# Attention stage: chunks, fold and normalisation reorganised around pairs of query tiles

A Trainium2 kernel in raw Bass, reviewed for correctness before it was run.

## The reference

~~~python
import numpy as np
import jax
import jax.numpy as jnp
def _softmax(x, axis=-1):
    return jax.nn.softmax(x, axis=axis)
def _gelu(x):
    return jax.nn.gelu(x, approximate=True)
def _silu(x):
    return jax.nn.silu(x)
def _sigmoid(x):
    return jax.nn.sigmoid(x)
def _layernorm(x, axis=-1, eps=1e-05):
    m = jnp.mean(x, axis=axis, keepdims=True)
    v = jnp.var(x, axis=axis, keepdims=True)
    return (x - m) / jnp.sqrt(v + eps)
def _scatter_add(tgt, idx, src, axis=0):
    return tgt.at[idx].add(src)
def _segment_sum(src, seg, n):
    return jax.ops.segment_sum(src, seg, n)
kernel_name = 'mk_prb_d1_jaxref_r4_553093'
def setup_inputs(seed: int=0):
    np.random.seed(seed)
    _w = jnp.asarray
    def _L0_attn_setup():
        import jax, jax.numpy as jnp
        import numpy as np
        B, N, D_IN, D_OUT, H = (2, 512, 256, 256, 16)
        HEAD_DIM = D_OUT // H
        key = jax.random.key(seed)
        ks = jax.random.split(key, 8)
        s = 0.02
        return {'x': jax.random.normal(ks[0], (B, N, D_IN), dtype=jnp.float32), 'Wq': jax.random.normal(ks[1], (D_IN, D_OUT), dtype=jnp.float32) * s, 'Wk': jax.random.normal(ks[2], (D_IN, D_OUT), dtype=jnp.float32) * s, 'Wv': jax.random.normal(ks[3], (D_IN, D_OUT), dtype=jnp.float32) * s, 'Wo': jax.random.normal(ks[4], (D_OUT, D_OUT), dtype=jnp.float32) * s, 'bo': jnp.zeros((D_OUT,), dtype=jnp.float32), 'w': jax.random.uniform(ks[5], (H,), dtype=jnp.float32), 'v': jax.random.uniform(ks[6], (H,), dtype=jnp.float32)}
    _L0_attn_in = _L0_attn_setup()
    def _L0_ffn_setup():
        import jax, jax.numpy as jnp
        import numpy as np
        E = 8
        TOPK = 2
        SCALE = 2.0
        key = jax.random.key(seed)
        ks = jax.random.split(key, 12)
        B, S, D, F, R = (2, 128, 256, 1024, 16)
        w = lambda k, shp: jax.random.normal(k, shp, dtype=jnp.float32) * 0.02
        return {'hidden_states': jax.random.normal(ks[0], (B, S, D), dtype=jnp.float32), 'gate_w': w(ks[1], (E, D)), 'w_gate': w(ks[2], (F, D)), 'w_up': w(ks[3], (F, D)), 'w_down': w(ks[4], (D, F)), 'A1': w(ks[5], (E, R, D)), 'B1': w(ks[6], (E, F, R)), 'A3': w(ks[7], (E, R, D)), 'B3': w(ks[8], (E, F, R)), 'A2': w(ks[9], (E, R, F)), 'B2': w(ks[10], (E, D, R))}
    _L0_ffn_in = _L0_ffn_setup()
    _d = {'L0_attn_x': _L0_attn_in['x'], 'L0_attn_Wq': _L0_attn_in['Wq'], 'L0_attn_Wk': _L0_attn_in['Wk'], 'L0_attn_Wv': _L0_attn_in['Wv'], 'L0_attn_Wo': _L0_attn_in['Wo'], 'L0_attn_bo': _L0_attn_in['bo'], 'L0_attn_w': _L0_attn_in['w'], 'L0_attn_v': _L0_attn_in['v'], 'L0_ffn_gate_w': _L0_ffn_in['gate_w'], 'L0_ffn_w_gate': _L0_ffn_in['w_gate'], 'L0_ffn_w_up': _L0_ffn_in['w_up'], 'L0_ffn_w_down': _L0_ffn_in['w_down'], 'L0_ffn_A1': _L0_ffn_in['A1'], 'L0_ffn_B1': _L0_ffn_in['B1'], 'L0_ffn_A3': _L0_ffn_in['A3'], 'L0_ffn_B3': _L0_ffn_in['B3'], 'L0_ffn_A2': _L0_ffn_in['A2'], 'L0_ffn_B2': _L0_ffn_in['B2']}
    _x0 = _d['L0_attn_x']
    _d['L0_attn_x'] = jax.random.normal(jax.random.fold_in(jax.random.key(seed), 1), (4, 2048, 256), dtype=_x0.dtype)
    del _x0
    return _d
def reference(L0_attn_x, L0_attn_Wq, L0_attn_Wk, L0_attn_Wv, L0_attn_Wo, L0_attn_bo, L0_attn_w, L0_attn_v, L0_ffn_gate_w, L0_ffn_w_gate, L0_ffn_w_up, L0_ffn_w_down, L0_ffn_A1, L0_ffn_B1, L0_ffn_A3, L0_ffn_B3, L0_ffn_A2, L0_ffn_B2):
    def _L0_attn_ref(x, Wq, Wk, Wv, Wo, bo, w, v):
        import jax, jax.numpy as jnp
        import numpy as np
        B, N, D_IN, D_OUT, H = (2, 512, 256, 256, 16)
        HEAD_DIM = D_OUT // H
        b, n, _ = x.shape
        h = w.shape[0]
        hd = Wq.shape[1] // h
        def proj(W):
            return (x @ W).reshape(b, n, h, hd).transpose(0, 2, 1, 3)
        q, k, val = (proj(Wq), proj(Wk), proj(Wv))
        pos = jnp.arange(n)
        R = jnp.abs(pos[:, None] - pos[None, :]).astype(x.dtype)
        wv = w[:, None, None]
        vv = v[:, None, None]
        R_hat = (1.0 + jnp.exp(vv)) / (1.0 + jnp.exp(vv - wv * R))
        scores = jax.nn.relu(jnp.einsum('bhqd,bhkd->bhqk', q, k)) * R_hat[None]
        causal = jnp.triu(jnp.ones((n, n), dtype=bool), k=1)
        scores = jnp.where(causal[None, None], -jnp.inf, scores)
        attn = jax.nn.softmax(scores / np.sqrt(hd).astype(x.dtype), axis=-1)
        ctx = jnp.einsum('bhqk,bhkd->bhqd', attn, val)
        ctx = ctx.transpose(0, 2, 1, 3).reshape(b, n, h * hd)
        return ctx @ Wo + bo
    def _L0_ffn_ref(hidden_states, gate_w, w_gate, w_up, w_down, A1, B1, A3, B3, A2, B2):
        import jax, jax.numpy as jnp
        import numpy as np
        E = 8
        TOPK = 2
        SCALE = 2.0
        B, S, D = hidden_states.shape
        x = hidden_states.reshape(-1, D)
        N = x.shape[0]
        probs = jax.nn.softmax(x @ gate_w.T, axis=-1)
        vals, idx = jax.lax.top_k(probs, TOPK)
        rw = vals / jnp.sum(vals, axis=-1, keepdims=True)
        weight = jnp.zeros((N, E), x.dtype).at[jnp.arange(N)[:, None], idx].add(rw)
        common_w1 = x @ w_gate.T
        common_w3 = x @ w_up.T
        d1 = jnp.einsum('enr,efr->enf', jnp.einsum('nd,erd->enr', x, A1), B1) * SCALE
        d3 = jnp.einsum('enr,efr->enf', jnp.einsum('nd,erd->enr', x, A3), B3) * SCALE
        act = jax.nn.silu(common_w1[None] + d1) * (common_w3[None] + d3)
        out = jnp.einsum('ne,enf->nf', weight, act) @ w_down.T
        z = jnp.einsum('enf,erf->enr', act, A2)
        out = out + jnp.einsum('ne,enr,edr->nd', weight, z, B2) * SCALE
        return out.reshape(B, S, D)
    x = L0_attn_x
    xn = _layernorm(x, axis=-1)
    x = x + _L0_attn_ref(xn, L0_attn_Wq, L0_attn_Wk, L0_attn_Wv, L0_attn_Wo, L0_attn_bo, L0_attn_w, L0_attn_v) + _L0_ffn_ref(xn, L0_ffn_gate_w, L0_ffn_w_gate, L0_ffn_w_up, L0_ffn_w_down, L0_ffn_A1, L0_ffn_B1, L0_ffn_A3, L0_ffn_B3, L0_ffn_A2, L0_ffn_B2)
    return x
_drawn_inputs = setup_inputs
def setup_inputs(seed=0):
    import zlib
    import numpy as np
    out = dict(_drawn_inputs(seed))
    spreads = {'L0_attn_bo': (0.0, 2.0)}
    factors = {'L0_attn_Wq': 8.0,
     'L0_attn_Wk': 8.0,
     'L0_attn_Wv': 8.0,
     'L0_attn_Wo': 8.0,
     'L0_attn_w': 8.0,
     'L0_attn_v': 8.0,
     'L0_ffn_gate_w': 8.0,
     'L0_ffn_A1': 8.0,
     'L0_ffn_B1': 8.0,
     'L0_ffn_A3': 8.0,
     'L0_ffn_B3': 8.0,
     'L0_ffn_A2': 8.0,
     'L0_ffn_B2': 8.0}
    for name, (base, spread) in spreads.items():
        noise = np.random.default_rng([zlib.crc32(name.encode()), seed]).standard_normal(out[name].shape)
        drawn = base * np.exp(spread * noise) if base else spread * noise
        out[name] = jnp.asarray(drawn.astype(out[name].dtype))
    for name, factor in factors.items():
        out[name] = (out[name] * factor).astype(out[name].dtype)
    return out
~~~

## The kernel before

This version passed the check below.

Parts that the change does not touch are left out, as marked.

~~~python
import concourse.bass as bass
from concourse import mybir
from contextlib import ExitStack
F32 = mybir.dt.float32
BF16 = mybir.dt.bfloat16
F16 = mybir.dt.float16
U32 = mybir.dt.uint32
ALU = mybir.AluOpType
ACT = mybir.ActivationFunctionType
P = 128
B, N, D = 4, 2048, 256
H, HD = 16, 16
F, E, R = 1024, 8, 16
ER = E * R
EPS = 1e-5
LORA_SCALE = 2.0
DT = D // P
FT = F // P
G = 512
GT = G // P
GB = N // G
TT = B * N // P
UW = 2 * ER + E
NP = 3
QK_STORES = 2 * DT * NP
PIECES = ["xT0", "xT1", "logits", "u0", "u1", "q0", "q1", "mask0", "mask1", "weight0", "weight1", "k0", "k1", "v0", "v1"]
NPC = len(PIECES)
JOBS = [(0, 0)] + [job for f in range(1, FT) for job in ((f, 0), (f - 1, 1))] + [(FT - 1, 1)]
NJ = len(JOBS)
JOB_AT = {job: n for n, job in enumerate(JOBS)}
NG1 = B * GB
def ffn_and_projections(nc, x, wq, wk, wv, bo, x_cols, wg, wu, b1, b3, wd, a2, b2, q_parts, k_parts, v_dram, y_dram, ident):
    ctx = ExitStack()
    with ctx:
        def sb(name, shape, dt=F32):
            return ctx.enter_context(nc.sbuf_tensor(name, shape, dt))
        def sem(name):
            return ctx.enter_context(nc.semaphore(name))
# ... lines 39 to 75 left out
        ps = ctx.enter_context(nc.psum_tensor("ps", [P, 8, G], F32))
# ... lines 77 to 102 left out
        def _(sp):
            def load_x(g):
                sp.dma_start(x_sb[:], x_rows[bass.ds(g, 1)].rearrange("a p t d -> (a p) t d")).then_inc(x_in, 16)
            def store_prepared(g, i):
                for m in range(2 * DT):
# ... lines 108 to 110 left out
                    for a in range(NP):
                        sp.dma_start(dst[heads, a, :, bass.ds(g * G, G)], parts[:, m, a, :]).then_inc(qk_stored, 16)
                sp.wait_ge(piece_out, g * NPC + NPC)
                sp.dma_start(v_rows[bass.ds(g, 1)].rearrange("a p t d -> (a p) t d"), v_sb[:]).then_inc(v_stored, 16)
            def prepare(g, i):
                load_x(0)
# ... lines 117 to 119 left out
            def work(g, i, prepares, loads):
# ... lines 121 to 125 left out
                sp.wait_ge(y_done, g * 2 + 4)
                sp.dma_start(y_rows[bass.ds(g, 1)].rearrange("a p t d -> (a p) t d"), y_sb[i][:]).then_inc(y_stored, 16)
            sp.dma_start(bo_sb[:], bo.rearrange("(a n) -> a n", a=1).to_broadcast([P, D])).then_inc(bo_in, 16)
            all_groups(sp, prepare, work)
            sp.wait_ge(qk_stored, 16 * QK_STORES * NG1 + 16)
# ... lines 131 to 133 left out
        def _(pool):
            nc.gpsimd.memset(ident[:], 0.0).then_inc(ident_step, 1)
            pool.wait_ge(ident_step, 1)
            nc.gpsimd.affine_select(out=ident[:], in_=ident[:], compare_op=ALU.not_equal, fill=1.0, base=0,
                                    pattern=[[-1, P]], channel_multiplier=1).then_inc(consts, 1)
            nc.gpsimd.iota(expert_of[:], pattern=[[1, E], [0, R]], base=0, channel_multiplier=0,
                           allow_small_or_imprecise_dtypes=True).then_inc(consts, 1)
            nc.gpsimd.memset(eps_col[:], EPS).then_inc(consts, 1)
            for free, n in ((y_stored, 32), (qk_stored, 16), (v_stored, 16), (y_done, 2), (act_done, NJ), (silu_w_done, NJ), (lora_done, 1), (zm_done, 2)):
                pool.sem_inc(free, n)
            def work(g, i, prepares, loads):
                for n, (f, s) in enumerate(JOBS):
                    pool.wait_ge(act_done, g * NJ + NJ + n - 2)
                    pool.wait_ge(silu_done, g * NJ + n + 1)
                    nc.gpsimd.tensor_tensor(silu_w[:, n % 3, :], silu[:, n % 3, :], weightT[i][:, s, :], ALU.mult).then_inc(silu_w_done, 1)
                    if s == 1 and f >= 1:
                        sum_slots(g, f - 1)
                sum_slots(g, FT - 1)
            def sum_slots(g, f):
                pool.wait_ge(act_done, g * NJ + NJ + JOB_AT[f, 1] + 1)
                pool.wait_ge(y_done, g * 2 + 2)
                nc.gpsimd.tensor_tensor(both[:, f, :], act[:, 0, f, :], act[:, 1, f, :], ALU.add).then_inc(both_done, 1)
            all_groups(pool, lambda g, i: None, work)
        @block.scalar
        def _(act_e):
            for dst, src in weight_loads:
                act_e.dma_start(dst, src).then_inc(weights_in, 16)
            act_e.wait_ge(consts, 3)
            copy = lambda dst, src: nc.scalar.activation(dst, src, ACT.Copy)
            def std_dev(g):
                act_e.wait_ge(stats_done, g + 1)
                nc.scalar.activation(std[:], mean_var[:, :, 1], ACT.Sqrt, bias=eps_col[:]).then_inc(std_done, 1)
            def piece(g, i, k):
# ... lines 167 to 169 left out
                if name == "q0":
                    act_e.wait_ge(dl_done, g + 1)
                    nc.scalar.activation(edl[:], dlogit[:], ACT.Exp).then_inc(edl_done, 1)
                if name == "v0":
                    act_e.wait_ge(v_stored, g * 16 + 16)
                if what in ("q", "k"):
                    m = t + (DT if what == "k" else 0)
                    if m >= 2:
                        act_e.wait_ge(rest_done, g * (2 * DT) + m - 1)
                if name == "u0":
                    act_e.wait_ge(lora_done, g + 1)
                act_e.wait_ge(piece_psum, g * NPC + k + 1)
                if what == "xT":
                    last = copy(xnT[i][:, t, :], bank)
# ... lines 184 to 200 left out
            def work(g, i, prepares, loads):
                if prepares:
                    std_dev(g + 1)
                for n, (f, s) in enumerate(JOBS):
                    act_e.wait_ge(silu_w_done, g * NJ + NJ + n - 2)
                    act_e.wait_ge(h_psum, g * NJ + n + 1)
                    nc.scalar.activation(silu[:, n % 3, :], ps[:, 2 * (f % 3), :], ACT.Silu).then_inc(silu_done, 1)
                    if prepares and n >= 1:
                        piece(g + 1, 1 - i, n - 1)
            all_groups(act_e, prepare, work)
        @block.vector
        def _(dve):
            dve.wait_ge(weights_in, 16 * len(weight_loads))
            for w in (b1_sb, b3_sb, b2_sb):
                nc.vector.tensor_scalar(w[:], w[:], LORA_SCALE, None, ALU.mult).then_inc(scaled, 1)
            dve.wait_ge(bo_in, 16)
            dve.wait_ge(consts, 3)
            def layer_norm(g, i):
# ... lines 219 to 226 left out
                dve.wait_ge(std_done, g + 1)
                nc.vector.reciprocal(rstd[:], std[:]).then_inc(rstd_done, 1)
                dve.wait_ge(rstd_done, g + 1)
                for t in range(GT):
                    last = nc.vector.tensor_scalar(xn[:, t, :], x_sb[:, t, :], mean_var[:, t, 0:1], rstd[:, t:t + 1], ALU.subtract, ALU.mult)
                last.then_inc(xn_done, 1)
            def start_y(g, i):
                dve.wait_ge(y_stored, g * 16 + 16)
                nc.vector.tensor_tensor(y_sb[i][:], x_sb[:], bo_sb[:].unsqueeze(1).to_broadcast([P, GT, D]), ALU.add).then_inc(x_used, 1)
            def split(g, m, out):
                if m == 0:
# ... lines 238 to 246 left out
            def experts(g):
                for t in range(GT):
                    nc.vector.max(top[:, t, :], logits[:, t, :]).then_inc(top_done, 1)
                dve.wait_ge(top_done, g * GT + GT)
                nc.vector.tensor_tensor(dlogit[:], top[:, :, 1], top[:, :, 0], ALU.subtract).then_inc(dl_done, 1)
# ... lines 252 to 262 left out
            def weights(g):
                dve.wait_ge(edl_done, g + 1)
                nc.vector.tensor_scalar(den[:], edl[:], 1.0, None, ALU.add).then_inc(den_done, 1)
                dve.wait_ge(den_done, g + 1)
                nc.vector.reciprocal(rw[:, 0, :], den[:]).then_inc(rw0_done, 1)
                dve.wait_ge(rw0_done, g + 1)
                nc.vector.tensor_tensor(rw[:, 1, :], edl[:], rw[:, 0, :], ALU.mult).then_inc(rw_done, 1)
                dve.wait_ge(rw_done, g + 1)
                nc.vector.tensor_copy(weight[:].rearrange("p s t c -> p (s t) c"),
                                      rw[:].rearrange("p s t -> p (s t)").unsqueeze(2).to_broadcast([P, 2 * GT, P])).then_inc(weight_done, 1)
            def masked(g, i):
                dve.wait_ge(piece_out, g * NPC + PIECES.index("mask1") + 1)
# ... lines 275 to 291 left out
            def work(g, i, prepares, loads):
                if prepares:
                    layer_norm(g + 1, 1 - i)
                for n, (f, s) in enumerate(JOBS):
                    if prepares and n == 5:
                        dve.wait_ge(piece_out, (g + 1) * NPC + PIECES.index("logits") + 1)
                    dve.wait_ge(silu_w_done, g * NJ + NJ + n + 1)
                    nc.vector.tensor_tensor(act[:, s, f, :], ps[:, 2 * (f % 3) + 1, :], silu_w[:, n % 3, :], ALU.mult).then_inc(act_done, 1)
                    if prepares and n in steps:
                        steps[n](g + 1, 1 - i)
                for s, z in enumerate((z_a, z_b)):
                    dve.wait_ge(z_psum, g * 2 + s + 1)
                    nc.vector.tensor_tensor(z[:], ps[:, 4 + s, :], maskT[i][:, s, :], ALU.mult).then_inc(zm_done, 1)
                dve.wait_ge(zm_done, g * 2 + 4)
                nc.vector.tensor_tensor(zT[:], z_a[:], z_b[:], ALU.add).then_inc(z_done, 1)
                for k in range(2):
                    dve.wait_ge(y_psum, g * 2 + k + 1)
                    y = y_sb[i][:, 2 * k:2 * k + 2, :].rearrange("p t d -> p (t d)")
                    nc.vector.tensor_tensor(y, ps[:, 6 + k, :], y, ALU.add).then_inc(y_done, 1)
            all_groups(dve, prepare, work)
        @block.tensor
        def _(pe):
            mm = nc.tensor.matmul
            pe.wait_ge(weights_in, 16 * len(weight_loads))
            pe.wait_ge(scaled, 3)
            pe.wait_ge(consts, 3)
            def piece(g, i, k, first=False):
                name = PIECES[k]
                what, t = name[:-1], int(name[-1]) if name[-1].isdigit() else 0
# ... lines 321 to 338 left out
                elif what in ("mask", "weight"):
                    pe.wait_ge(mask_done if what == "mask" else weight_done, g + 1)
                    src = mask if what == "mask" else weight
                    for n in range(GT):
# ... lines 343 to 352 left out
            def work(g, i, prepares, loads):
                pe.wait_ge(lora_done, g + 2)
                for n, (f, s) in enumerate(JOBS):
# ... lines 356 to 368 left out
                    else:
                        pe.wait_ge(act_done, g * NJ + NJ + JOB_AT[f, 0] + 1)
                        for b, out, a in ((b1_sb, gate, 0), (b3_sb, up, 1)):
                            last = mm(out, b[:, cols], loraT[i][:, 1, a, :], start=False, stop=True, skip_group_check=True)
                    last.then_inc(h_psum, 1)
                    if prepares and n >= 1:
                        piece(g + 1, 1 - i, n - 1)
                pe.wait_ge(act_done, g * NJ + NJ + JOB_AT[FT - 3, 1] + 1)
                for s in range(2):
                    for f in range(FT):
                        if f >= FT - 2:
                            pe.wait_ge(act_done, g * NJ + NJ + JOB_AT[f, s] + 1)
                        last = mm(ps[:, 4 + s, :], a2_sb[:, f, :], act[:, s, f, :], start=(f == 0), stop=(f == FT - 1))
                    last.then_inc(z_psum, 1)
                if prepares:
                    pe.wait_ge(piece_out, (g + 1) * NPC + NPC)
                pe.wait_ge(both_done, g * FT + FT)
                for n in range(GT):
                    out, tile = ps[:, 6 + n // 2, (n % 2) * D:(n % 2 + 1) * D], slice(n * P, (n + 1) * P)
                    for f in range(FT):
                        mm(out, both[:, f, tile], wd_sb[:, f, :], start=(f == 0), stop=False)
                    if n == 0:
                        pe.wait_ge(z_done, g + 1)
                    last = mm(out, zT[:, tile], b2_sb[:], start=False, stop=True)
                    if n % 2:
                        last.then_inc(y_psum, 1)
            all_groups(pe, prepare, work)
QT = N // P
SLOT = 1024
CHUNK = 512
CB = CHUNK // P
QW = 32
ROWS = 8 * HD
MASKED = -1e30
SM_SCALE = 1.0 / HD ** 0.5
TABLE = P - 1 + N
OG = G // P
def attention(nc, q_parts, k_parts, v_dram, table, w, v, v_all, ident):
    ctx = ExitStack()
    with ctx:
        def sb(name, shape, dt=F32):
            return ctx.enter_context(nc.sbuf_tensor(name, shape, dt))
        def sem(name):
            return ctx.enter_context(nc.semaphore(name))
        DC = N // P
# ... lines 414 to 416 left out
        NROW = 8
        hide = sb("hide", [P, P])
        w_neg, v_bc, ev1 = sb("w_neg", [P, H]), sb("v_bc", [P, H]), sb("ev1", [P, H])
        qx = [sb(f"qx{j}", [P, N], BF16) for j in range(B)]
        kx = [sb(f"kx{j}", [P, N], BF16) for j in range(B)]
        vx = [sb(f"vx{j}", [P, QT, QW]) for j in range(B)]
        none = sb("none", [P, P], BF16)
        rows = [sb(f"rows{i}", [P, N]) for i in range(NROW)]
        factors = rows[0][:, 0:H * DC].rearrange("p (h c) -> p h c", h=H)
        dist = rows[1][:, 0:DC]
        top = sb("row_max", [P, 8])
        unused = sb("unused", [P, 8])
        probs = [sb(f"probs{i}", [P, CHUNK]) for i in range(4)]
        o_parts = [sb(f"o_parts{i}", [P, G]) for i in range(2)]
        fold = sb("fold", [P, QW])
        inv = sb("inv", [P, 2, OG])
        ps = ctx.enter_context(nc.psum_tensor("ps_attn", [P, 8, G], F32))
        const_step, consts, wv_in, wv_done, ev_done = (sem(n) for n in ("const_step", "a_consts", "wv_in", "wv_done", "ev_done"))
        decay_done, factor_step, table_stored = sem("decay_done"), sem("factor_step"), sem("table_stored")
        factor_in, factor_taken, spare_stored = sem("factor_in"), sem("factor_taken"), sem("spare_stored")
        qk_in = [sem(f"qk_in{j}") for j in range(B)]
        v_in, vx_done = sem("v_in"), sem("vx_done")
        s_psum, scaled = sem("s_psum"), sem("s_scaled")
        row_done, diag_done = sem("row_done"), sem("diag_done")
        t_psum, probs_done = sem("t_psum"), sem("probs_done")
        pv_done = sem("pv_done")
        o_done, f_psum = sem("o_done"), sem("f_psum")
        inv_done, normed = sem("inv_done"), sem("normed")
        tiles = [jt for b in range(0, B, 2) for i in range(QT) for jt in ((b, QT - 1 - i), (b + 1, i))]
        slots, chunks = [], []
        for n, (j, t) in enumerate(tiles):
            keys = (t + 1) * P
            slots += [(n, k, min(SLOT, keys - k)) for k in range(0, keys, SLOT)]
            chunks += [(n, kb, min(CB, t + 1 - kb)) for kb in range(0, t + 1, CB)]
        NT, NS, NC, NG = len(tiles), len(slots), len(chunks), len(tiles) // OG
        assert NS % 2 == 0 and NC % 4 == 0 and NT % 2 == 0 and NG % 2 == 0
        slots_of = [[c for c, s in enumerate(slots) if s[0] == n] for n in range(NT)]
        chunks_of = [[c for c, s in enumerate(chunks) if s[0] == n] for n in range(NT)]
        last_chunk = [chunks_of[n][-1] for n in range(NT)]
        last_of = [max(n for n in range(NT) if tiles[n][0] == j) for j in range(B)]
        first_of = [min(n for n in range(NT) if tiles[n][0] == j) for j in range(B)]
        tile_of = lambda c: c // NS * NT + slots[c % NS][0]
        ends_tile = lambda c: tile_of(c + 1) != tile_of(c)
        end_slot = lambda n: n // NT * NS + slots_of[n % NT][-1]
        first_key_block = lambda c: c // NS * sum(kn for _, _, kn in slots) // P + sum(kn for _, _, kn in slots[:c % NS]) // P
        LAG_O, LAG_F = 3, 4
        LAG_P = 2
        evac_after = {min(last_chunk[OG * g + OG - 1] + LAG_O, NC - 1): g for g in range(NG)}
        fold_after = {min(last_chunk[OG * g + OG - 1] + LAG_F, NC - 1): g for g in range(NG)}
        LEAD = 18
        AHEAD = next(c for c in range(NS) if first_key_block(c) > LEAD)
        slots_after, made, t_blocks = [[] for _ in range(NC + 1)], AHEAD, 0
        norm_before = {}
        for k in range(NC + 1):
            tile = chunks[k][0] if k < NC else NT
            while made < NS + AHEAD and (made <= end_slot(tile) + 1 or k == NC
                                         or first_key_block(made) <= t_blocks + LEAD and tile_of(made - 2) - NROW < tile):
                slots_after[k].append(made)
                made += 1
            t_blocks += chunks[k][2] if k < NC else 0
            g = fold_after.get(k - 1 - LAG_P)
            if g is not None and g < NG - 1:
                norm_before.setdefault(min(max(made, end_slot(chunks[k - 1][0]) + 2), NS + AHEAD), []).append(g)
        norm_before.setdefault(NS + AHEAD, []).append(NG - 1)
        LOADS = 5
        credits = [(s_psum, NS), (scaled, 2), (t_psum, NC), (probs_done, 2), (pv_done, NC), (f_psum, 2), (normed, 2)]
        assert len(probs) == 4
        block = ctx.enter_context(nc.Block())
        @block.sync
        def _(sp):
            sp.dma_start(w_neg[:], w.rearrange("(a n) -> a n", a=1).to_broadcast([P, H])).then_inc(wv_in, 16)
            sp.dma_start(v_bc[:], v.rearrange("(a n) -> a n", a=1).to_broadcast([P, H])).then_inc(wv_in, 16)
            for b in range(B):
                sp.dma_start(v_all[:, b * QT:(b + 1) * QT, :], v_dram[b].rearrange("(t p) d -> p t d", p=P)).then_inc(v_in, 16)
            for m in (q_parts, k_parts):
                sp.dma_start(m[H].rearrange("a d t -> (a d) t"), m[0].rearrange("a d t -> (a d) t")).then_inc(spare_stored, 16)
# ... lines 493 to 496 left out
            def load_factor(h):
                sp.dma_start(factor_next[:], bass.AP(tensor=table.tensor, offset=h * TABLE, ap=[[1, P], [1, N]])).then_inc(factor_in, 16)
            def load_qk(h, j):
                q = q_parts[bass.ds(h, 1), :, :, j * N:(j + 1) * N].rearrange("h a d t -> (h a d) t")
                k = k_parts[bass.ds(h, 1), :, :, j * N:(j + 1) * N].rearrange("h a d t -> (h a) d t")
                sp.dma_start(qx[j][0:2 * NP * HD, :], q.unsqueeze(0).to_broadcast([2, NP * HD, N])).then_inc(qk_in[j], 16)
                sp.dma_start(qx[j][2 * NP * HD:ROWS, :], q[0:2 * HD, :]).then_inc(qk_in[j], 16)
                for a, (r0, r1) in enumerate(((0, 3), (3, 6), (6, 8))):
                    sp.dma_start(kx[j][r0 * HD:r1 * HD, :], k[a:a + 1].to_broadcast([r1 - r0, HD, N])).then_inc(qk_in[j], 16)
            for j in range(B):
                load_qk(0, j)
# ... lines 508 to 510 left out
            with sp.Fori(0, H) as h:
                sp.wait_ge(factor_taken, h + 1)
                load_factor(h + 1)
                for j in range(B):
                    sp.wait_ge(s_psum, h * NS + NS + slots_of[last_of[j]][-1] + 1)
                    load_qk(h + 1, j)
            for j in range(B):
                sp.wait_ge(qk_in[j], 16 * LOADS * (H + 1))
            sp.wait_ge(factor_in, 16 * (H + 1))
        @block.gpsimd
        def _(pool):
            nc.gpsimd.iota(dist, pattern=[[1, DC]], base=0, channel_multiplier=DC, allow_small_or_imprecise_dtypes=True).then_inc(consts, 1)
            nc.gpsimd.memset(zero[:], 0.0).then_inc(const_step, 1)
            nc.gpsimd.memset(hide[:], 0.0).then_inc(const_step, 1)
            nc.gpsimd.memset(fold[:], 0.0).then_inc(const_step, 1)
            nc.gpsimd.memset(none[:], 0.0).then_inc(consts, 1)
            for j in range(B):
                nc.gpsimd.memset(vx[j][:], 0.0).then_inc(const_step, 1)
            pool.wait_ge(const_step, 3 + B)
            for j in range(B):
                nc.gpsimd.memset(vx[j][:, :, HD:HD + 1], 1.0).then_inc(consts, 1)
            nc.gpsimd.affine_select(out=hide[:], in_=hide[:], compare_op=ALU.is_ge, fill=MASKED, base=0,
                                    pattern=[[-1, P]], channel_multiplier=1).then_inc(consts, 1)
            for i in range(CB):
                nc.gpsimd.affine_select(out=fold[:], in_=fold[:], compare_op=ALU.not_equal, fill=1.0, base=-QW * i,
                                        pattern=[[-1, QW]], channel_multiplier=1).then_inc(const_step, 1)
                pool.wait_ge(const_step, 4 + B + i)
            for free, n in credits:
                pool.sem_inc(free, n)
            pool.wait_ge(consts, 3 + B)
            pool.sem_inc(consts, 1)
            with pool.Fori(0, H) as h:
                for n, (j, t) in enumerate(tiles):
                    if n == first_of[j]:
                        pool.wait_ge(v_in, 16 * B)
                        pool.wait_ge(pv_done, h * NC + last_chunk[last_of[j]] + 1)
                    pool.wait_ge(row_done, h * NT + n + 1)
                    diag = rows[n % NROW][:, t * P:(t + 1) * P]
                    nc.gpsimd.tensor_tensor(diag, diag, hide[:], ALU.add).then_inc(diag_done, 1)
                    if n == first_of[j]:
                        nc.gpsimd.tensor_copy(vx[j][:, :, 0:HD], v_all[:, bass.ds(j * QT, QT), bass.ds(h * HD, HD)]).then_inc(vx_done, 1)
        @block.scalar
        def _(act_e):
            act_e.wait_ge(wv_in, 32)
            nc.scalar.activation(ev1[:], v_bc[:], ACT.Exp).then_inc(ev_done, 1)
            act_e.wait_ge(wv_done, 2)
            act_e.wait_ge(consts, 4 + B)
            for h in range(H):
                nc.scalar.activation(factors[:, h, :], dist, ACT.Exp, scale=w_neg[:, h:h + 1], bias=v_bc[:, h:h + 1]).then_inc(decay_done, 1)
            with act_e.Fori(0, H) as h:
                for c, (n, kb, m) in enumerate(chunks):
                    act_e.wait_ge(pv_done, h * NC + NC + c - 3)
                    act_e.wait_ge(t_psum, h * NC + NC + c + 1)
                    nc.scalar.activation(probs[c % 4][:, 0:m * P], ps[:, 4 + c % 2, 0:m * P], ACT.Exp, scale=SM_SCALE).then_inc(probs_done, 1)
                    if c in evac_after:
                        g = evac_after[c]
                        act_e.wait_ge(f_psum, h * NG + g + 1)
                        act_e.wait_ge(pv_done, h * NC + NC + last_chunk[OG * g + OG - 1] + 1)
                        nc.scalar.activation(o_parts[g % 2][:], ps[:, 6 + g % 2, :], ACT.Copy).then_inc(o_done, 1)
        @block.vector
        def _(dve):
            dve.wait_ge(wv_in, 32)
            nc.vector.tensor_scalar(w_neg[:], w_neg[:], -1.0, None, ALU.mult).then_inc(wv_done, 1)
            dve.wait_ge(ev_done, 1)
            nc.vector.tensor_scalar(ev1[:], ev1[:], 1.0, None, ALU.add).then_inc(wv_done, 1)
            dve.wait_ge(consts, 4 + B)
            dve.wait_ge(wv_done, 2)
            dve.wait_ge(decay_done, H)
            nc.vector.tensor_scalar(factors, factors, 1.0, None, ALU.add).then_inc(factor_step, 1)
            dve.wait_ge(factor_step, 1)
            nc.vector.reciprocal(factors, factors).then_inc(factor_step, 1)
            dve.wait_ge(factor_step, 2)
            nc.vector.tensor_tensor(factors, factors, ev1[:].unsqueeze(2).to_broadcast([P, H, DC]), ALU.mult).then_inc(factor_step, 1)
            def take_factor(h):
                dve.wait_ge(factor_in, h * 16 + 16)
                dve.wait_ge(scaled, h * NS + 2)
                nc.vector.tensor_copy(factor[:], factor_next[:]).then_inc(factor_taken, 1)
            def invert(h, g):
                dve.wait_ge(f_psum, h * NG + g + 3)
                nc.vector.reciprocal(inv[:, g % 2, :], ps[:, 6 + g % 2, 0:OG * QW].rearrange("p (t c) -> p t c", c=QW)[:, :, HD]).then_inc(inv_done, 1)
            def normalise(h, g):
                o = ps[:, 6 + g % 2, 0:OG * QW].rearrange("p (t c) -> p t c", c=QW)
                dve.wait_ge(inv_done, h * NG + g + 1)
                for i in range(2):
                    order = slice(OG - 2, None, -2) if i == 0 else slice(1, None, 2)
                    j = tiles[OG * g + i][0]
                    first = min(t for b, t in tiles[OG * g:OG * g + OG] if b == j)
                    ins = nc.vector.tensor_tensor(v_all[:, bass.ds(j * QT + first, OG // 2), bass.ds(h * HD, HD)], o[:, order, 0:HD],
                                                  inv[:, g % 2, order].unsqueeze(2).to_broadcast([P, OG // 2, HD]), ALU.mult)
                ins.then_inc(normed, 1)
            def less_max(h, n, c):
                t = tiles[n % NT][1]
                row = rows[n % NROW][:, 0:(t + 1) * P]
                dve.wait_ge(scaled, h * NS + c + 3)
                nc.vector.tensor_scalar(row, row, 0.0, top[:, c % 8:c % 8 + 1], ALU.max, ALU.subtract).then_inc(row_done, 1)
            def scale(h, c):
                n, k0, kn = tile_of(c), slots[c % NS][1], slots[c % NS][2]
                if c % NS == 0:
                    take_factor(h + c // NS)
                dve.wait_ge(s_psum, h * NS + NS + c + 1)
                if k0:
                    dve.wait_ge(scaled, h * NS + c + 2)
                else:
                    old = n - NROW + NT
                    dve.wait_ge(t_psum, h * NC + old // NT * NC + last_chunk[old % NT] + 1)
                if c % NS == 0:
                    dve.wait_ge(factor_taken, h + c // NS + 1)
                nc.vector.memset(unused[:, c % 8:c % 8 + 1], 0.0)
                at_k0 = tiles[n % NT][1] * P + P - 1 - k0
                row = factor[:, at_k0::-1] if at_k0 == kn - 1 else factor[:, at_k0:at_k0 - kn:-1]
                so_far = top[:, (c - 1) % 8:(c - 1) % 8 + 1] if k0 else 0.0
                nc.vector.tensor_tensor_reduce(out=rows[n % NROW][:, k0:k0 + kn], in0=ps[:, 2 * (c % 2):2 * (c % 2) + 2, :].rearrange("p a b -> p (a b)")[:, 0:kn],
                                               in1=row, scale=1.0, scalar=so_far,
                                               op0=ALU.mult, op1=ALU.max, accum_out=top[:, c % 8:c % 8 + 1]).then_inc(scaled, 1)
            def tile_behind(h, c):
                if c > 0 and ends_tile(c - 1):
                    less_max(h, tile_of(c - 1), c - 1)
            for c in range(AHEAD):
                scale(0, c)
                tile_behind(0, c)
            with dve.Fori(0, H) as h:
                for c in range(AHEAD, NS + AHEAD):
                    for g in norm_before.get(c, []):
                        invert(h, g)
                    scale(h, c)
                    for g in norm_before.get(c, []):
                        normalise(h, g)
                    tile_behind(h, c)
                for g in norm_before[NS + AHEAD]:
                    invert(h, g)
                    normalise(h, g)
        @block.tensor
        def _(pe):
            mm = nc.tensor.matmul
            pe.wait_ge(consts, 4 + B)
            def scores(h, c):
                h, c = (h + 1, c - NS) if c >= NS else (h, c)
                n, k0, kn = slots[c]
                j, t = tiles[n]
                if n == first_of[j] and k0 == 0:
                    pe.wait_ge(qk_in[j], h * (16 * LOADS) + 16 * LOADS)
                pe.wait_ge(scaled, h * NS + c + 1)
                for i, k in enumerate(range(0, kn, G)):
                    wd = min(G, kn - k)
                    last = mm(ps[:, 2 * (c % 2) + i, 0:wd], qx[j][:, t * P:(t + 1) * P], kx[j][:, k0 + k:k0 + k + wd], start=True, stop=True)
                last.then_inc(s_psum, 1)
            for c in range(AHEAD):
                scores(0, c)
            with pe.Fori(0, H) as h:
                def transposed(c):
                    n, kb, m = chunks[c]
                    pe.wait_ge(row_done, h * NT + n + 1)
                    if c == last_chunk[n]:
                        pe.wait_ge(diag_done, h * NT + n + 1)
                    pe.wait_ge(probs_done, h * NC + c + 1)
                    for i in range(m):
                        last = nc.tensor.transpose(ps[:, 4 + c % 2, i * P:(i + 1) * P], rows[n % NROW][:, (kb + i) * P:(kb + i + 1) * P], ident[:])
                    last.then_inc(t_psum, 1)
                def output(c):
                    n, kb, m = chunks[c]
                    j, t = tiles[n]
                    g = n // OG
                    if kb == 0 and n == first_of[j]:
                        pe.wait_ge(vx_done, h * B + j + 1)
                    if kb == 0 and n % OG == 0:
                        pe.wait_ge(normed, h * NG + g + 1)
                    pe.wait_ge(probs_done, h * NC + c + 3)
                    cols = slice((n % OG) * P, (n % OG + 1) * P)
                    for i in range(CB):
                        o = ps[i * QW:(i + 1) * QW, 6 + g % 2, cols]
                        if i < m:
                            last = mm(o, vx[j][:, kb + i, :], probs[c % 4][:, i * P:(i + 1) * P], start=(kb == 0), stop=(kb + i + CB > t))
                        elif kb == 0:
                            last = mm(o, none[:, 0:QW], none[:], start=True, stop=True)
                    last.then_inc(pv_done, 1)
                def folded(g):
                    pe.wait_ge(o_done, h * NG + g + 1)
                    for i in range(OG):
                        last = mm(ps[:, 6 + g % 2, i * QW:(i + 1) * QW], o_parts[g % 2][:, i * P:(i + 1) * P], fold[:], start=True, stop=True)
                    last.then_inc(f_psum, 1)
                for c in slots_after[0]:
                    scores(h, c)
                for c in range(NC):
                    transposed(c)
                    for s in slots_after[c + 1]:
                        scores(h, s)
                    if c >= LAG_P:
                        output(c - LAG_P)
                        if c - LAG_P in fold_after:
                            folded(fold_after[c - LAG_P])
                for c in range(NC - LAG_P, NC):
                    output(c)
                folded(NG - 1)
def output_projection(nc, wo, y_dram, ctx_all, ident, out):
    ctx = ExitStack()
    with ctx:
        def sb(name, shape, dt=F32):
            return ctx.enter_context(nc.sbuf_tensor(name, shape, dt))
        def sem(name):
            return ctx.enter_context(nc.semaphore(name))
# ... lines 711 to 713 left out
        ps = ctx.enter_context(nc.psum_tensor("ps_out", [P, 8, G], F32))
# ... lines 715 to 718 left out
        NGR = B * GB
# ... lines 720 to 735 left out
        @block.scalar
        def _(act_e):
            for g in range(NGR):
                if g >= 2:
                    act_e.wait_ge(a_psum, g - 1)
                for t in range(DT):
                    act_e.wait_ge(cT_psum, g * DT + t + 1)
                    nc.scalar.activation(ctxT[g % 2][:, t, :], ps[:, 2 * (g % 2) + t, :], ACT.Copy).then_inc(cT_done, 1)
        @block.vector
        def _(dve):
            for g in range(NGR):
                dve.wait_ge(y_in[g % 2], 16 * (g // 2 + 1))
                dve.wait_ge(a_psum, g + 1)
                y2 = y[g % 2][:].rearrange("p t d -> p (t d)")
                nc.vector.tensor_tensor(y2, ps[:, 4 + 2 * (g % 2):6 + 2 * (g % 2), :].rearrange("p t d -> p (t d)"), y2, ALU.add).then_inc(summed, 1)
        @block.tensor
        def _(pe):
# ... lines 753 to 772 left out
def program(nc, x, wq, wk, wv, wo, bo, w, v, x_cols, wg, wu, b1, b3, wd, a2, b2, out):
    ctx = ExitStack()
    with ctx:
        q_parts = nc.dram_tensor("q_parts", [H + 1, NP, HD, B * N], BF16, kind="Internal").ap()
        k_parts = nc.dram_tensor("k_parts", [H + 1, NP, HD, B * N], BF16, kind="Internal").ap()
        table = nc.dram_tensor("table", [H + 1, TABLE], F32, kind="Internal").ap()
        y_dram = nc.dram_tensor("y_dram", [B, N, D], F32, kind="Internal").ap()
        v_dram = nc.dram_tensor("v_dram", [B, N, D], F32, kind="Internal").ap()
        ident = ctx.enter_context(nc.sbuf_tensor("ident", [P, P], F32))
        ffn_and_projections(nc, x, wq, wk, wv, bo, x_cols, wg, wu, b1, b3, wd, a2, b2, q_parts, k_parts, v_dram, y_dram, ident)
        v_all = ctx.enter_context(nc.sbuf_tensor("v_all", [P, TT, D], F32))
        attention(nc, q_parts, k_parts, v_dram, table, w, v, v_all, ident)
        output_projection(nc, wo, y_dram, v_all, ident, out)
def kernel(**inputs):
# ... lines 787 to 801 left out
    args = {n: nc.dram_tensor(n, t.shape, F32, kind="ExternalInput").ap() for n, t in arrays.items()}
    out = nc.dram_tensor("out", [B, N, D], F32, kind="ExternalOutput").ap()
# ... lines 804 to 806 left out
~~~

## The change

The change makes one attention chunk cover two adjacent query tiles of a batch with two key blocks each, instead of one tile with four. Every chunk then carries three or four useful 128x128 blocks: the head needs 144 chunks instead of 160, and eight output groups instead of sixteen. Each output group now holds eight tiles, so the fold matrix gets a second half and the reciprocals cover eight columns. The scores run further ahead (`LEAD = 44`) because a pair needs both of its rows before its first transpose.

~~~diff
--- before.py
+++ after.py
@@ -395,9 +395,9 @@
             all_groups(pe, prepare, work)
 QT = N // P
 SLOT = 1024
 CHUNK = 512
-CB = CHUNK // P
+CB = CHUNK // P // 2
 QW = 32
 ROWS = 8 * HD
 MASKED = -1e30
 SM_SCALE = 1.0 / HD ** 0.5
@@ -427,10 +427,10 @@
         top = sb("row_max", [P, 8])
         unused = sb("unused", [P, 8])
         probs = [sb(f"probs{i}", [P, CHUNK]) for i in range(4)]
         o_parts = [sb(f"o_parts{i}", [P, G]) for i in range(2)]
-        fold = sb("fold", [P, QW])
-        inv = sb("inv", [P, 2, OG])
+        fold = sb("fold", [P, 2 * QW])
+        inv = sb("inv", [P, 2, 2 * OG])
         ps = ctx.enter_context(nc.psum_tensor("ps_attn", [P, 8, G], F32))
         const_step, consts, wv_in, wv_done, ev_done = (sem(n) for n in ("const_step", "a_consts", "wv_in", "wv_done", "ev_done"))
         decay_done, factor_step, table_stored = sem("decay_done"), sem("factor_step"), sem("table_stored")
         factor_in, factor_taken, spare_stored = sem("factor_in"), sem("factor_taken"), sem("spare_stored")
@@ -441,43 +441,44 @@
         t_psum, probs_done = sem("t_psum"), sem("probs_done")
         pv_done = sem("pv_done")
         o_done, f_psum = sem("o_done"), sem("f_psum")
         inv_done, normed = sem("inv_done"), sem("normed")
-        tiles = [jt for b in range(0, B, 2) for i in range(QT) for jt in ((b, QT - 1 - i), (b + 1, i))]
+        tiles = [(j, t) for b in range(0, B, 2) for i in range(0, QT, 2) for j, last in ((b, QT - 1 - i), (b + 1, i + 1)) for t in (last, last - 1)]
         slots, chunks = [], []
         for n, (j, t) in enumerate(tiles):
             keys = (t + 1) * P
             slots += [(n, k, min(SLOT, keys - k)) for k in range(0, keys, SLOT)]
-            chunks += [(n, kb, min(CB, t + 1 - kb)) for kb in range(0, t + 1, CB)]
-        NT, NS, NC, NG = len(tiles), len(slots), len(chunks), len(tiles) // OG
+            if n % 2 == 0:
+                chunks += [(n // 2, kb, CB + min(CB, t - kb)) for kb in range(0, t + 1, CB)]
+        NT, NS, NC, NG = len(tiles), len(slots), len(chunks), len(tiles) // 2 // OG
         assert NS % 2 == 0 and NC % 4 == 0 and NT % 2 == 0 and NG % 2 == 0
         slots_of = [[c for c, s in enumerate(slots) if s[0] == n] for n in range(NT)]
-        chunks_of = [[c for c, s in enumerate(chunks) if s[0] == n] for n in range(NT)]
-        last_chunk = [chunks_of[n][-1] for n in range(NT)]
+        last_chunk = [max(c for c, s in enumerate(chunks) if s[0] == n // 2) for n in range(NT)]
+        last_of_group = [last_chunk[2 * OG * (g + 1) - 1] for g in range(NG)]
         last_of = [max(n for n in range(NT) if tiles[n][0] == j) for j in range(B)]
         first_of = [min(n for n in range(NT) if tiles[n][0] == j) for j in range(B)]
         tile_of = lambda c: c // NS * NT + slots[c % NS][0]
         ends_tile = lambda c: tile_of(c + 1) != tile_of(c)
         end_slot = lambda n: n // NT * NS + slots_of[n % NT][-1]
         first_key_block = lambda c: c // NS * sum(kn for _, _, kn in slots) // P + sum(kn for _, _, kn in slots[:c % NS]) // P
         LAG_O, LAG_F = 3, 4
         LAG_P = 2
-        evac_after = {min(last_chunk[OG * g + OG - 1] + LAG_O, NC - 1): g for g in range(NG)}
-        fold_after = {min(last_chunk[OG * g + OG - 1] + LAG_F, NC - 1): g for g in range(NG)}
-        LEAD = 18
+        evac_after = {min(last_of_group[g] + LAG_O, NC - 1): g for g in range(NG)}
+        fold_after = {min(last_of_group[g] + LAG_F, NC - 1): g for g in range(NG)}
+        LEAD = 44
         AHEAD = next(c for c in range(NS) if first_key_block(c) > LEAD)
         slots_after, made, t_blocks = [[] for _ in range(NC + 1)], AHEAD, 0
         norm_before = {}
         for k in range(NC + 1):
-            tile = chunks[k][0] if k < NC else NT
-            while made < NS + AHEAD and (made <= end_slot(tile) + 1 or k == NC
+            tile = 2 * chunks[k][0] if k < NC else NT
+            while made < NS + AHEAD and (made <= end_slot(tile + 1) + 1 or k == NC
                                          or first_key_block(made) <= t_blocks + LEAD and tile_of(made - 2) - NROW < tile):
                 slots_after[k].append(made)
                 made += 1
             t_blocks += chunks[k][2] if k < NC else 0
             g = fold_after.get(k - 1 - LAG_P)
             if g is not None and g < NG - 1:
-                norm_before.setdefault(min(max(made, end_slot(chunks[k - 1][0]) + 2), NS + AHEAD), []).append(g)
+                norm_before.setdefault(min(max(made, end_slot(2 * chunks[k - 1][0] + 1) + 2), NS + AHEAD), []).append(g)
         norm_before.setdefault(NS + AHEAD, []).append(NG - 1)
         LOADS = 5
         credits = [(s_psum, NS), (scaled, 2), (t_psum, NC), (probs_done, 2), (pv_done, NC), (f_psum, 2), (normed, 2)]
         assert len(probs) == 4
@@ -530,10 +531,11 @@
             for j in range(B):
                 nc.gpsimd.memset(vx[j][:, :, HD:HD + 1], 1.0).then_inc(consts, 1)
             nc.gpsimd.affine_select(out=hide[:], in_=hide[:], compare_op=ALU.is_ge, fill=MASKED, base=0,
                                     pattern=[[-1, P]], channel_multiplier=1).then_inc(consts, 1)
-            for i in range(CB):
-                nc.gpsimd.affine_select(out=fold[:], in_=fold[:], compare_op=ALU.not_equal, fill=1.0, base=-QW * i,
+            for i in range(2 * CB):
+                half = fold[:, i // CB * QW:(i // CB + 1) * QW]
+                nc.gpsimd.affine_select(out=half, in_=half, compare_op=ALU.not_equal, fill=1.0, base=-QW * i,
                                         pattern=[[-1, QW]], channel_multiplier=1).then_inc(const_step, 1)
                 pool.wait_ge(const_step, 4 + B + i)
             for free, n in credits:
                 pool.sem_inc(free, n)
@@ -564,9 +566,9 @@
                     nc.scalar.activation(probs[c % 4][:, 0:m * P], ps[:, 4 + c % 2, 0:m * P], ACT.Exp, scale=SM_SCALE).then_inc(probs_done, 1)
                     if c in evac_after:
                         g = evac_after[c]
                         act_e.wait_ge(f_psum, h * NG + g + 1)
-                        act_e.wait_ge(pv_done, h * NC + NC + last_chunk[OG * g + OG - 1] + 1)
+                        act_e.wait_ge(pv_done, h * NC + NC + last_of_group[g] + 1)
                         nc.scalar.activation(o_parts[g % 2][:], ps[:, 6 + g % 2, :], ACT.Copy).then_inc(o_done, 1)
         @block.vector
         def _(dve):
             dve.wait_ge(wv_in, 32)
@@ -586,18 +588,17 @@
                 dve.wait_ge(scaled, h * NS + 2)
                 nc.vector.tensor_copy(factor[:], factor_next[:]).then_inc(factor_taken, 1)
             def invert(h, g):
                 dve.wait_ge(f_psum, h * NG + g + 3)
-                nc.vector.reciprocal(inv[:, g % 2, :], ps[:, 6 + g % 2, 0:OG * QW].rearrange("p (t c) -> p t c", c=QW)[:, :, HD]).then_inc(inv_done, 1)
+                nc.vector.reciprocal(inv[:, g % 2, :], ps[:, 6 + g % 2, 0:2 * OG * QW].rearrange("p (t c) -> p t c", c=QW)[:, :, HD]).then_inc(inv_done, 1)
             def normalise(h, g):
-                o = ps[:, 6 + g % 2, 0:OG * QW].rearrange("p (t c) -> p t c", c=QW)
+                o = ps[:, 6 + g % 2, 0:2 * OG * QW].rearrange("p (t c) -> p t c", c=QW)
                 dve.wait_ge(inv_done, h * NG + g + 1)
-                for i in range(2):
-                    order = slice(OG - 2, None, -2) if i == 0 else slice(1, None, 2)
-                    j = tiles[OG * g + i][0]
-                    first = min(t for b, t in tiles[OG * g:OG * g + OG] if b == j)
-                    ins = nc.vector.tensor_tensor(v_all[:, bass.ds(j * QT + first, OG // 2), bass.ds(h * HD, HD)], o[:, order, 0:HD],
-                                                  inv[:, g % 2, order].unsqueeze(2).to_broadcast([P, OG // 2, HD]), ALU.mult)
+                for p in range(OG):
+                    order = slice(2 * p + 1, 2 * p - 1 if p else None, -1)
+                    j, t = tiles[2 * (OG * g + p) + 1]
+                    ins = nc.vector.tensor_tensor(v_all[:, bass.ds(j * QT + t, 2), bass.ds(h * HD, HD)], o[:, order, 0:HD],
+                                                  inv[:, g % 2, order].unsqueeze(2).to_broadcast([P, 2, HD]), ALU.mult)
                 ins.then_inc(normed, 1)
             def less_max(h, n, c):
                 t = tiles[n % NT][1]
                 row = rows[n % NROW][:, 0:(t + 1) * P]
@@ -657,37 +658,39 @@
             for c in range(AHEAD):
                 scores(0, c)
             with pe.Fori(0, H) as h:
                 def transposed(c):
-                    n, kb, m = chunks[c]
-                    pe.wait_ge(row_done, h * NT + n + 1)
-                    if c == last_chunk[n]:
-                        pe.wait_ge(diag_done, h * NT + n + 1)
+                    pair, kb, m = chunks[c]
+                    pe.wait_ge(row_done, h * NT + 2 * pair + 2)
+                    if c == last_chunk[2 * pair]:
+                        pe.wait_ge(diag_done, h * NT + 2 * pair + 2)
                     pe.wait_ge(probs_done, h * NC + c + 1)
                     for i in range(m):
-                        last = nc.tensor.transpose(ps[:, 4 + c % 2, i * P:(i + 1) * P], rows[n % NROW][:, (kb + i) * P:(kb + i + 1) * P], ident[:])
+                        n, k = 2 * pair + i // CB, kb + i % CB
+                        last = nc.tensor.transpose(ps[:, 4 + c % 2, i * P:(i + 1) * P], rows[n % NROW][:, k * P:(k + 1) * P], ident[:])
                     last.then_inc(t_psum, 1)
                 def output(c):
-                    n, kb, m = chunks[c]
-                    j, t = tiles[n]
-                    g = n // OG
-                    if kb == 0 and n == first_of[j]:
+                    pair, kb, m = chunks[c]
+                    j = tiles[2 * pair][0]
+                    g = pair // OG
+                    if kb == 0 and 2 * pair == first_of[j]:
                         pe.wait_ge(vx_done, h * B + j + 1)
-                    if kb == 0 and n % OG == 0:
+                    if kb == 0 and pair % OG == 0:
                         pe.wait_ge(normed, h * NG + g + 1)
                     pe.wait_ge(probs_done, h * NC + c + 3)
-                    cols = slice((n % OG) * P, (n % OG + 1) * P)
-                    for i in range(CB):
+                    cols = slice((pair % OG) * P, (pair % OG + 1) * P)
+                    for i in range(2 * CB):
+                        t, k = tiles[2 * pair + i // CB][1], kb + i % CB
                         o = ps[i * QW:(i + 1) * QW, 6 + g % 2, cols]
                         if i < m:
-                            last = mm(o, vx[j][:, kb + i, :], probs[c % 4][:, i * P:(i + 1) * P], start=(kb == 0), stop=(kb + i + CB > t))
+                            last = mm(o, vx[j][:, k, :], probs[c % 4][:, i * P:(i + 1) * P], start=(kb == 0), stop=(k + CB > t))
                         elif kb == 0:
                             last = mm(o, none[:, 0:QW], none[:], start=True, stop=True)
                     last.then_inc(pv_done, 1)
                 def folded(g):
                     pe.wait_ge(o_done, h * NG + g + 1)
                     for i in range(OG):
-                        last = mm(ps[:, 6 + g % 2, i * QW:(i + 1) * QW], o_parts[g % 2][:, i * P:(i + 1) * P], fold[:], start=True, stop=True)
+                        last = mm(ps[:, 6 + g % 2, 2 * i * QW:2 * (i + 1) * QW], o_parts[g % 2][:, i * P:(i + 1) * P], fold[:], start=True, stop=True)
                     last.then_inc(f_psum, 1)
                 for c in slots_after[0]:
                     scores(h, c)
                 for c in range(NC):
~~~

## The check

The check is the build for the chip, then a run in the instruction-level simulator with its race detector on. The run must end, and the outputs must be finite and agree with the reference within bounds. The ways it can end:

A. it passes
B. a data race: two accesses to the same memory (SBUF, PSUM or DRAM) that nothing orders, a PSUM bank conflict among them
C. a semaphore race: a wait that different increments can meet, or an increment or clear that is not ordered with a wait and can change what the wait sees
D. deadlock or hang: instructions wait on each other for ever, whether the build finds the cycle, the simulator stops, or the run times out
E. NaN or inf turns up in an output or on the way
F. wrong values: finite, but they differ from the reference by more than the check allows
G. a read of memory that was never written or still holds another tile's data, or an access out of bounds
H. the build refuses the kernel: no space, an operand or instruction that the hardware rules do not allow, or a check of the builder such as low-precision accumulation
I. the chip stops the program with an error

## The review, before the run

**Counts.** `tiles` yields pairs (last, last-1) with `last` odd: (0,15),(0,14),(1,1),(1,0),(0,13)… This gives NT=64 and NS=96. A pair has (last+1)/2 chunks, and two neighbouring pairs have 9. So NC=144, NG=8 and each group has 18 chunks. All four divisibility asserts hold. NS and NT are multiples of 8, so `top[c % 8]` and `rows[n % NROW]` stay aligned across heads.

**Chunk shape.** `CB + min(CB, t - kb)` is 4, except in the last chunk (kb=last-1), where it is 3. Blocks 0 and 1 belong to tile `last`, blocks 2 and 3 to tile `last-1`. The missing block is the fully masked one. ACT reads exactly `0:m * P`, which is what PE transposed.

**Diagonal blocks.** Block `last` of the first tile and block `last-1` of the second appear only in the last chunk. That chunk waits `diag_done` for `2 * pair + 2`. Earlier chunks read keys up to last-2, disjoint from the Pool write.

**Output PSUM, banks 6 and 7.** Quadrant i accumulates keys `kb + i % CB`, with `start=(kb == 0)`. A start clears bits over the bank in that quadrant, but the earlier pair is already complete there. `stop=(k + CB > t)` uses each tile's own t and closes every quadrant. For last=1, quadrant 3 gets the `none` matmul, so ACT never copies unwritten PSUM.

**Fold.** `base=-QW * i` in half `i // CB` makes columns 0–31 sum quadrants 0 and 1, and columns 32–63 sum quadrants 2 and 3. Four folds fill 256 columns, exactly what `invert` reads. The four `const_step` waits keep their old values.

**Normalise.** `order` selects 2p+1 then 2p, that is tiles last-1 and last. They are stored at `j * QT + t` with t=last-1. All 64 tiles are covered once, and the explicit negative stops are at least 1. The DVE write of `v_all` follows Pool's read through `vx_done`, `pv_done`, `o_done` and `f_psum`.

**Bank reuse.** Group g's first output waits for normalise(g-2) through `normed` and its credit of 2. `o_parts` waits for fold(g-2), and the copy waits `last_of_group[g]`. NG is even, so head boundaries keep the parity. `t_psum`, `pv_done` and `probs_done` are all based on NC consistently, and `last_chunk` is still indexed by tile.

**Least trusted: the static PE/DVE schedule.** Key-block starts for slots 0–8 are 0, 8, 16, 24, 31, 33, 34, 42, 48, so AHEAD=8. Transposing a pair needs `less_max` of its second tile, which runs after scale(end_slot+1). The condition `made <= end_slot(tile + 1) + 1` forces that score out first. scale(end_slot+1) belongs to tile+2 and needs row tile-6, already transposed. Slots sent early satisfy `tile_of(made - 2) - NROW < tile`, where `tile` is the pair's first tile, so the two-slot PSUM credit cannot close a cycle.

**Norm placement.** Fold g is issued at PE iteration 18(g+1)+5, and `invert` is placed at or after `made` for the following k. Every score before the fold therefore needs only earlier DVE work. `normalise(g)` also needs scale(pos). Its tile is at most about tile(k)+10, so its row needs the next pair transposed. In group splits 8/1/7/2, 6/3/5/4, 4/5/3/6 and 2/7/1/8, that pair finishes by offset 14. PE does not wait for `normed` until the next group's output begins, at offset 20. For g=6 the position is 96, below 104; g=7 runs at the loop's end, after the final fold.

**Head boundary.** The last pair forces slot 96, which needs the next factor and q/k for j=0, both loaded mid-head. The final batch at k==NC needs rows up to tile 60, all transposed.

**Space and numerics.** SBUF grows by about 160 bytes per partition. The visible tiles plus two factor rows come to about 198 KiB of the roughly 208 KiB that the Trainium skill's SBUF page calls usable. Only the fp32 summation order changes.

Chances: A 89%, B 2%, C 1%, D 4%, E 0.5%, F 2%, G 0.5%, H 1%, I 0%.

Forecast: A

## The result

The version passed the check.

## Which parts matter

Each of these was run through the same check:

- the change without its part at lines 399 to 432 (from `CB = CHUNK // P`) of the kernel before: was refused by the build ("IndexError: slice (Some(32), Some(64), None) for dimension 1 is out of range [0, 32] for [128, 32] /   line 807, in kernel: program(nc, out=out, **args) /   line 787, in program: attention(nc, q_parts, k_parts, v_dram, table, w, v, v_all, ident)")
- the change without its part at lines 568 to 599 (from `act_e.wait_ge(pv_done, h * NC + NC + last_chunk[OG * g + OG - 1] + 1)`) of the kernel before: was refused by the build ("AssertionError: reciprocal free size mismatch: AP[0] has 8 elements per partition, AP[1] has 4 elements per partition /   line 788, in program: attention(nc, q_parts, k_parts, v_dram, table, w, v, v_all, ident) /   line 572, in attention: @block.vector")
- the change without its part at lines 661 to 689 (from `n, kb, m = chunks[c]`) of the kernel before: was refused by the build ("IndexError: slice (Some(2048), Some(2176), None) for dimension 1 is out of range [0, 2048] for [128, 2048] /   line 785, in program: attention(nc, q_parts, k_parts, v_dram, table, w, v, v_all, ident) /   line 643, in attention: @block.tensor")

## Why

The version passed. The orders and numbers below are worked out from the code. The three runs with a part left out were all refused at build over shapes or indices. They show that the parts must change together, and say nothing about semaphores or the schedule.

**Blocks of a chunk.** `CB + min(CB, t - kb)` gives 4, and 3 in a pair's last chunk. In the first pair that chunk has `kb` = 14. Its third block is now key block 14 of the second tile, by `n, k = 2 * pair + i // CB, kb + i % CB`. The old `kb + i` makes it key block 16, columns 2048 to 2176 of a 2048-column row. The run without the part at lines 661 to 689 reports exactly that slice.

**Fold and reciprocals.** `half` puts quadrants 0 and 1 in columns 0–31 and quadrants 2 and 3 in columns 32–63. Four folds fill `0:2 * OG * QW`, that is 256 columns. The run without the part at lines 399 to 432 keeps `fold` at 32 columns, so slice 32 to 64 is refused. The run without the part at lines 568 to 599 sets 8 reciprocals against 4.

**Reading a finished group.** Group 7 ends with chunk 143, and `evac_after` clamps its copy to the same chunk 143. There ACT's own `pv_done` wait covers only chunks 0 to 139, and its `t_psum` wait for the transposes of chunk 143 covers outputs up to chunk 140, which PE issues before them. The wait `last_of_group[g] + 1` supplies chunks 141 to 143. The old index `last_chunk[OG * g + OG - 1]` means tile 31 and chunk 71, which adds nothing. The copy of bank 7 would then race with the last outputs of its group (not run). For groups 0 to 6 the copy comes three chunks after the group's end, and the transposes that ACT has waited for there already follow the group's last output in PE's order.

**Diagonals.** Block `last` of the first tile and block `last - 1` of the second are read only in the pair's last chunk, after `diag_done` reaches `2 * pair + 2`. One less would leave the second tile's diagonal block unordered against Pool's add of `hide` (not run).

**Scores ahead of transposes.** `transposed` waits for the second row of the pair. DVE finishes that row at `tile_behind`, one slot after the tile's last slot. Two things send that slot in time:
- `made <= end_slot(tile + 1) + 1` forces it.
- A pair with last tile L has 2L+1 key blocks, at most 31, so `LEAD = 44` also reaches it.

With both old values (`LEAD` 18 and `end_slot(tile) + 1`) only scores 0 to 2 would come first. In PE's code, `transposed(0)` would stand ahead of score 3. PE would wait there for the second row, whose scale on DVE waits for score 3, so both would stop (not run).

**Accumulators.** `start=(kb == 0)` clears bits over the bank in one quadrant, but the earlier pairs in that bank are already complete. For L = 1 the `none` matmul writes the fourth quadrant, so the copy reads no unwritten PSUM. Group g starts after `normalise(g - 2)`, through `normed` and its credit of 2.

**Output order.** `slice(2 * p + 1, 2 * p - 1 if p else None, -1)` picks tile L-1, then L, and stores them from t = L-1.

**Not settled.** The new tile order and the fold construction on Pool were not left out alone, and no run changed a single wait, credit or lead. Nothing shown says whether the new form is faster, or how close the values came to the bounds. Some lines are left out above.

## On a chip

The order rests on the semaphores and the queue order in the code, but the run covered one timing model, and nothing shown ran on a chip. The Trainium skill's page "PSUM — Partial Sum Buffer" says that two engines on one bank and quadrant at once end a run with status 1004, and that a group whose bits another start cleared gives wrong numbers with no error. The alternation of banks 6 and 7 between PE, ACT and DVE therefore still deserves a comparison on hardware.

## The review in hindsight

The review was right. It named the static PE and DVE schedule as the least trusted place and closed it with numbers: AHEAD = 8 from the key-block starts, the forced slot `end_slot(tile + 1) + 1`, and the position of each reciprocal after the fold. It also derived the shape of the last chunk, three blocks with the masked one absent, and the slice that the third refused run reports arises in such a chunk.

Two steps were thinner. "Its tile is at most about tile(k)+10" was stated without its derivation. It does follow from `tile_of(made - 2) - NROW < tile`: the last slot sent has its second predecessor at tile + 7 at most, and the position lies three slots beyond that predecessor.

For `last_of_group` it said only that the copy waits for it. It did not note that the last group's copy is clamped to chunk 143, where ACT's other waits reach only the output of chunk 140, so this line alone covers chunks 141 to 143.

## What to carry to other kernels

When the unit of work changes from one tile to a pair, recompute every index into a per-tile table, and every wait built from one, with the first and the last real numbers. The runs here show the build refusing half-converted shapes and slices. A wait value or a lead distance has no shape to compare, so work out which last write each wait covers and which later instruction of the same queue it might need.
